# A change to a kernel

A Trainium2 kernel in raw Bass. Each change is traced through the code before it is run; then its result is given, and at the end why.

## The inputs

The reference program's inputs, by name, type and shape:

~~~text
x: float32 [6250, 256]
src: int32 [200000]
dst: int32 [200000]
L0_gnn_W: float32 [256, 256]
L0_gnn_b: float32 [256]
L0_mix_Wqkv: float32 [768, 256]
L0_mix_ln1_g: float32 [256]
L0_mix_ln1_b: float32 [256]
L0_mix_W1: float32 [256, 256]
L0_mix_b1: float32 [256]
L0_mix_W2: float32 [256, 256]
L0_mix_b2: float32 [256]
L0_mix_ln2_g: float32 [256]
L0_mix_ln2_b: float32 [256]
L0_ffn_gate_w: float32 [256, 8]
L0_ffn_gate_b: float32 [8]
L0_ffn_w1: float32 [8, 256, 1024]
L0_ffn_b1: float32 [8, 1024]
L0_ffn_w2: float32 [8, 1024, 256]
L0_ffn_b2: float32 [8, 256]
~~~

## The kernel

This version passes the check below. Parts that the changes do not touch are left out, as marked.

~~~python
from contextlib import ExitStack
import numpy as np
import concourse.bass as bass
from concourse import mybir
ALU = mybir.AluOpType
ACT = mybir.ActivationFunctionType
F32 = mybir.dt.float32
F32R = mybir.dt.float32r
BF16 = mybir.dt.bfloat16
F16 = mybir.dt.float16
I32 = mybir.dt.int32
AX = mybir.AxisListType
P = 128
N = 6250
C = 256
CH = C // P
E = 200000
NBLK = -(-N // P)
# ... lines 19 to 36 left out
NKV = -(-NBLK // KVB)
# ... lines 38 to 69 left out
def wait(eng, sem, value):
    if isinstance(value, int) and value <= 0:
        return
    eng.wait_ge(sem, value)
# ... lines 74 to 81 left out
def build(nc, x, srcR, dstR, dstF, gW, gb, WqkvT, ln1g, ln1b, W1T, b1, W2T, b2, ln2g, ln2b, gateW, gateb,
          w1, fb1, w2, fb2, out):
    feats = nc.dram_tensor("node_features", (NPAD, ROW), F32, kind="Internal").ap()
    with ExitStack() as top:
# ... lines 86 to 92 left out
        ident = sb("ident", [P, P])
# ... lines 94 to 131 left out
        w1t_sb = sb("w1t_sb", [P, CH, C])
# ... lines 133 to 135 left out
        cols = {k: sb("col_" + k, [P, CH]) for k in ("b1", "ln1g", "ln1b")}
# ... lines 137 to 145 left out
def prepare(nc, sb, ps, sem, g):
    (x, dstR, dstF, acc, res, halves, item_chunk, item_dst, place_in, item_block, ncol, rstd, nmr, dinv, headmask,
     ident, col, eps_ln, wq_sb, w1t_sb, w2t_sb, dma_w, consts, v1, sqd) = (g[k] for k in (
        "x", "dstR", "dstF", "acc", "res", "halves", "item_chunk", "item_dst", "place_in", "item_block", "ncol",
        "rstd", "nmr", "dinv", "headmask", "ident", "col", "eps_ln", "wq_sb", "w1t_sb", "w2t_sb", "dma_w",
# ... lines 151 to 166 left out
    with ExitStack() as st:
# ... lines 168 to 245 left out
        def _(sp):
# ... lines 247 to 255 left out
            sp.dma_start(w1t_sb[:], g["W1T"].rearrange("(k p) c -> p k c", p=P)).then_inc(dma_w, 16)
# ... lines 257 to 264 left out
            with nc.allow_non_contiguous_dma("small per-feature columns"):
                for k in ("b1", "ln1g", "ln1b"):
                    sp.dma_start(g["cols"][k][:], g[k].rearrange("(k p) -> p k", p=P)).then_inc(dma_w, 16)
            sp.wait_ge(dma_w, 16 * 13)
        @block.gpsimd
        def _(pool):
# ... lines 271 to 275 left out
            nc.gpsimd.memset(ident[:], 0.0).then_inc(consts, 1)
            pool.wait_ge(consts, 6)
            nc.gpsimd.affine_select(below[:], below[:], [[1, P]], ALU.is_gt, 0.0, 0, -1).then_inc(consts, 1)
            nc.gpsimd.affine_select(ident[:], ident[:], [[-1, P]], ALU.not_equal, 1.0, 0, 1).then_inc(consts, 1)
# ... lines 280 to 526 left out
        def _(s):
            s.wait_ge(consts, 8)
            nc.scalar.activation(spare[:], eps_ln[:], ACT.Sqrt)
            def root(i):
                w = slice(STD[i][0] * GR, STD[i][1] * GR)
                s.wait_ge(stat, w.stop)
                nc.scalar.activation(rstd[:, w], mv[:, w, 1], ACT.Sqrt, bias=eps_ln[:]).then_inc(std_ok, 1)
# ... lines 534 to 572 left out
        def _(t_):
# ... lines 574 to 591 left out
            def transposes(t):
# ... lines 593 to 595 left out
                for b in bs:
                    for a in range(CH):
                        mm = pe.transpose(p_tr[t % 2][:, b % 2 * CH + a, :], res[:, b, a * P:(a + 1) * P], ident[:])
# ... lines 599 to 661 left out
def edges_to_output(nc, sb, ps, sem, g):
    (srcR, dstR, acc, res, node16, item_chunk, item_dst, place_in, item_block, ncol, sqd, rstd, nmr, kvz, ident, col,
     wq_sb, w1t_sb, w2t_sb, dma_w, v1, headmask) = (g[k] for k in (
        "srcR", "dstR", "acc", "res", "halves", "item_chunk", "item_dst", "place_in", "item_block", "ncol", "sqd", "rstd",
        "nmr", "kvz", "ident", "col", "wq_sb", "w1t_sb", "w2t_sb", "dma_w", "v1", "headmask"))
# ... lines 667 to 671 left out
    first_mix = NKV
# ... lines 673 to 691 left out
    with ExitStack() as st:
# ... lines 693 to 703 left out
        x1n = work.take("x1n", [P, C])
        x1r = work.take("x1r", [P, 2, C])
        x1T = work.take("x1T", [P, CH, P])
        gT = work.take("gT", [P, CH, P])
# ... lines 708 to 737 left out
        slot_lo, slot_hi = work.take("slot_lo", [P, RGM], I32), work.take("slot_hi", [P, RGM], I32)
        low_part = work.take("low_part", [P, NS])
        node_f, gone = work.take("node_f", [P, NS]), work.take("gone", [P, NS])
        routed = Space(nc, g["mix_at"], mix_end)
        hbuf_at = -(-routed.at // 32) * 32
        xT = routed.take("xT_r", [P, XT, 2 * CH, P])
        one_hi = routed.take("one_hi_r", [P, 2, RGM, NS], BF16)
        lg, cand, cur = routed.take("lg", G8), routed.take("cand", G8), routed.take("cur", G8)
        routed.at += 2 * 2 * P * 4 - 3 * 4 * RGM * EXP
        assert NBUF * CAPE * 4 <= routed.at - hbuf_at
        hbuf = nc.alloc_sbuf_tensor_at("hbuf", [P, NBUF, CAPE], F32, offset=hbuf_at)
        rows_at = -(-routed.at // 32) * 32
        rows = routed.take("rows", [P, 2, RT, ROW])
        one_lo = nc.alloc_sbuf_tensor_at("one_lo_r", [P, 2, RGM, P], BF16, offset=rows_at)
        node_of = nc.alloc_sbuf_tensor_at("node_of", [P, 2, RGM, 2, NS], BF16, offset=rows_at + 4 * RGM * P)
        assert 4 * RGM * P + 8 * RGM * NS <= 8 * RT * ROW
        edges = Space(nc, g["halves_at"], g["halves_end"])
        w1h, w1l = edges.take("w1h", [P, CH, F], F32R), edges.take("w1l", [P, CH, F], F32R)
        w2raw = edges.take("w2raw", [P, FT, C])
        fb2_b = edges.take("fb2_b", [P, EXP, C])
        xe, yv = edges.take("xe", [P, 2, C]), edges.take("yv", [P, NBUF, C])
        lists = Space(nc, late_at, late_end)
        w1raw = lists.take("w1raw", [P, CH, F])
        bTh, bTl = lists.take("bTh", [P, CH, CAPE], F32R), lists.take("bTl", [P, CH, CAPE], F32R)
        assert 4 * CH * F <= 2 * NBLK * 2 * VI
        nodes = Space(nc, g["nodes_at"], g["nodes_end"])
        hTh, hTl = nodes.take("hTh", [P, FT, RT * P], F32R), nodes.take("hTl", [P, FT, RT * P], F32R)
        w2h, w2l = nodes.take("w2h", [P, FT, C], F32R), lists.take("w2l", [P, FT, C], F32R)
        finite = edges.take("finite", [P, NBUF, C], I32)
        kept, oo = edges.take("kept", [P, NBUF, C]), edges.take("oo", [P, 2, C])
        fbias = edges.take("fbias", [P, 2, C])
        p_b = [ps(f"p_b{i}", [P, 512], st) for i in range(2)]
        p_m = ps("p_m", [P, 512], st)
        p_s = ps("p_s", [P, 512], st)
        p_t = ps("p_t", [P, 4, P], st)
        p_q = ps("p_q", [P, 4, P], st)
        p_nd = ps("p_nd", [P, CH, 2 * P], st)
        p_y = ps("p_y", [P, 512], st)
# ... lines 776 to 782 stand in the diff
        DENSE_AT = 2
        EDGES_AT = 4
        LASTSTEP = (NV + 1) * SPV + X2_AT + 2
        e_t = [p_t, p_q]
        e_f = [*p_b, p_m, p_nd[:].rearrange("p a c -> p (a c)")]
        e_y = [p_s, p_y]
        turned_rows, p_l, p_in, p_map = p_t, p_q[:].rearrange("p a c -> p (a c)"), e_f[3], p_y
        edge_rows, coded_rows, coded, turned_codes, codes_ok = (sem(n, st) for n in (
            "edge_rows", "coded_rows", "coded", "turned_codes", "codes_ok"))
        iota_ok, one_src_ok, one_edge_ok, built, filled = (sem(n, st) for n in (
            "iota_ok", "one_src_ok", "one_edge_ok", "built", "filled"))
        dense_ok, high_moved, moved, sel_ok, combined, added, started, biased, positive_ok = (sem(n, st) for n in (
            "dense_ok", "high_moved", "moved", "sel_ok", "combined", "added", "started", "biased", "positive_ok"))
        kx_ok, kxT_ok, kr_ok, kv_act, k_ok, kvz_st = (sem("k_" + n, st) for n in ("xn", "xnT", "kr", "act", "k", "z"))
        xn_ok, xnT_ok, q_rel, q_exp, qT_ok, den_ok = (sem("m_" + n, st) for n in (
            "xn", "xnT", "qrel", "qexp", "qT", "den"))
        t_mul, t_add, s_st1, var1, roots = (sem("m_" + n, st) for n in (
            "tmul", "tadd", "st1", "var1", "roots"))
        x1n_ok, x1T_ok, gelu_ok = (sem("m_" + n, st) for n in ("x1n", "x1T", "gelu"))
        s_st2, var2, yn_ok, fin = (sem("m_" + n, st) for n in ("st2", "var2", "yn", "fin"))
        ln1b_in, bias_sum, x1_scaled, x1_row, y_sum = (sem("m_" + n, st) for n in (
            "ln1b", "biassum", "x1scaled", "x1row", "ysum"))
        (lg_ok, mean_ps, centred, x2_ok, var_ok, std, cols_ok, turned, xT_ok, l_ps, dv, bn_ok, e_ok, e_act,
         oh_ok, cum, one_lo_ok, one_hi_ok, low_node, high_node, mapped, scaled, slots_ok) = (sem("r_" + n, st) for n in (
            "lg", "mean", "centred", "x2", "var", "std", "cols", "turned", "xT", "lps", "dv", "bn", "e",
            "eact", "oh", "cum", "onelo", "onehi", "lownode", "highnode", "mapped", "scaled", "slots"))
        d_w1, d_w2 = sem("d_w1", st), sem("d_w2", st)
        sent = [sem(f"e_sent{i}", st) for i in range(2)]
        dma_x2 = sem("dma_x2", st)
        (bh_ok, bl_ok, f1_ps, r_ok, hi_ok, lo_ok, f2_ps, pb_ok, y_ok, fin_ok, sign_ok, kept_ok, sum_ok, o_ok,
         w1h_ok, w1l_ok, w2h_ok, w2l_ok) = (sem("e_" + n, st) for n in (
            "bh", "bl", "f1", "r", "hi", "lo", "f2", "pb", "y", "fin", "sign", "kept", "sum", "o", "w1h", "w1l",
            "w2h", "w2l"))
        block = st.enter_context(nc.Block())
        def step_of(q):
            return q * MIX_STEPS // NHALF
        def halves_at(step):
            return [q for q in range(step * NHALF // MIX_STEPS, min((step + 2) * NHALF // MIX_STEPS + 1, NHALF))
                    if step_of(q) == step]
        def steps_by(it, k):
            return step_of(it * PER + k) + 1
        def route_step(j):
            return max(MIX_STEPS + 8 + j * ((NV - MIX_PERIODS) * SPV) // NBLK, (j + 27) * SPV + X2_AT + 1)
        def routes_at(step):
            return [j for j in range(NBLK) if route_step(j) == step]
        def dense_range(j):
            n = SPV - DENSE_AT
            return range(max(j - DENSE_AT, 0) * NBLK // n, max(j - DENSE_AT + 1, 0) * NBLK // n)
        def kv_turned(b):
            return steps_by(b // KVB, b % KVB * KSTEP)
        def kv_made(b):
            return steps_by(b // KVB, b % KVB * KSTEP + 2)
        def kv_summed(b):
            return kv_made(b + 1)
        def x_turned(b):
            return steps_by(first_mix + b, X_AT)
        def queries_made(b):
            return steps_by(first_mix + b, Q_AT)
# ... lines 841 to 847 stand in the diff
            return steps_by(first_mix + b + 2, Y_AT)
        def dyn(tile, b):
            return tile[:, bass.ds(b, 1), 0:C].rearrange("p a c -> p (a c)")
        def size(gi):
            return RB[gi + 1] - RB[gi]
        def blocks(gi):
            return slice(RB[gi], RB[gi + 1])
        def pairs(gi):
            return range(RB[gi] // 2, -(-RB[gi + 1] // 2))
        def blocks_of(t):
            return range(2 * t, min(2 * t + 2, NBLK))
        def nrows(t):
            return P if t < RT - 1 else LASTR
        def halves(e):
            if isinstance(e, int) and e == 0:
                return [(0, 0), (1, 0), (0, 1), (1, 1)] + [(j, h) for j in range(2, FT) for h in range(2)]
            return [(j, h) for j in range(FT) for h in range(2)]
        def both_at(e, j):
            return max(c for c, (i, h) in enumerate(halves(e)) if i == j) + 1
        def w1_piece(w, q):
            n = F * CH // PC
            return w[:, q * n // F, q * n % F:q * n % F + n]
        def w2_piece(w, q):
            return w[:, q * FT // PC:(q + 1) * FT // PC, :]
        def all_experts(eng, expert):
            for e in range(2):
                expert(e, e, True)
            with eng.Fori(1, EXP // 2 - 1) as it:
                for u in range(2):
                    expert(it * 2 + u, u, True)
            expert(EXP - 2, 0, True)
            expert(EXP - 1, 1, False)
        def wait_rows(eng, e, u, t):
            if u == 0:
                wait_apart(eng, gathered[t], e * 8 + 16, dma_fb, 32)
            else:
                rows_of_edges = 16 * (CROWS[t + 1] - CROWS[t]) if t + 1 < len(CROWS) else 0
                wait_apart(eng, arrived[t], e * 8 + 8 + rows_of_edges, dma_fb, 32)
        def load_w1(sp, e):
            sp.dma_start(w1raw[:], w1[bass.ds(e, 1)].rearrange("e (k p) f -> p (e k) f", p=P)).then_inc(d_w1, 16)
# ... lines 888 to 921 left out
                    sp.wait_ge(w2l_ok, e * PC + PC)
                    load_w2(sp, e + 1)
            all_experts(sp, expert)
        @block.gpsimd
        def _(pool):
            nc.gpsimd.iota(iota4[:], [[1, P], [0, IB]], 0, 0, allow_small_or_imprecise_dtypes=True).then_inc(iota_ok, 1)
            def edges_of(q):
                wait(pool, coded_rows, q)
                nc.gpsimd.indirect_dma_start(src_e[:], None, srcR,
                                             bass.IndirectOffsetOnAxis(item_chunk[:, q:q + 1], 0)
                                             ).then_inc(edge_rows, 16)
                nc.gpsimd.indirect_dma_start(dst_e[:], None, dstR,
                                             bass.IndirectOffsetOnAxis(item_chunk[:, q:q + 1], 0)
                                             ).then_inc(edge_rows, 16)
            def finish(c, n):
                if n == 0:
                    pool.wait_ge(yn_ok, c + 1)
                    nc.gpsimd.tensor_tensor(yn[:], yn[:], g["bias_b"]["ln2g"][:], ALU.mult).then_inc(fin, 1)
                if n == 1:
                    pool.wait_ge(fin, c * 3 + 1)
                    nc.gpsimd.tensor_tensor(yn[:], yn[:], g["bias_b"]["ln2b"][:], ALU.add).then_inc(fin, 1)
                if n == 2:
                    pool.wait_ge(fin, c * 3 + 2)
                    nc.gpsimd.tensor_tensor(dyn(res, c), dyn(res, c), yn[:], ALU.add).then_inc(fin, 1)
            def row_scaled(c):
                pool.wait_ge(x1n_ok, c + 1)
                wait(pool, y_sum, c - 1)
                nc.gpsimd.tensor_tensor(x1r[:, c % 2, :], x1n[:], g["bias_b"]["ln1g"][:], ALU.mult
                                        ).then_inc(x1_scaled, 1)
            def row_biased(c):
                pool.wait_ge(x1_scaled, c + 1)
                nc.gpsimd.tensor_tensor(x1r[:, c % 2, :], x1r[:, c % 2, :], g["bias_b"]["b2"][:], ALU.add
                                        ).then_inc(x1_row, 1)
            def step(s):
                T, j = divmod(s, SPV)
                if T % 2 == 1 and j == EDGES_AT and (T + 3) // 2 < NGRP:
                    edges_of((T + 3) // 2)
# ... lines 959 to 969 stand in the diff
                                    ).then_inc(bias_sum, 1)
            for q in range(2):
                edges_of(q)
            pool.wait_ge(bias_sum, 1)
            for n in range(LASTSTEP):
                step(n)
            def load_rows(e):
                for t in range(RT):
                    r, k = nrows(t), e * RT + t
                    nc.gpsimd.indirect_dma_start(
                        rows[0:r, e % 2, t, :], None, feats, bass.IndirectOffsetOnAxis(slot_row[0:r, k:k + 1], 0)
                        ).then_inc((gathered if e % 2 == 0 else arrived)[t], 16)
            pool.wait_ge(slots_ok, 2)
            pool.wait_ge(dma_out, 16 * NFEAT)
            load_rows(0)
            pool.wait_ge(dma_x2, 16 * NX2)
            if CAPE > CAP:
                nc.gpsimd.memset(bTh[:, :, CAP:CAPE].bitcast(F32), 0.0).then_inc(pads, 1)
                nc.gpsimd.memset(bTl[:, :, CAP:CAPE].bitcast(F32), 0.0).then_inc(pads, 1)
            nc.gpsimd.memset(hTh[:, :, CAPE:RT * P].bitcast(F32), 0.0).then_inc(pads, 1)
            nc.gpsimd.memset(hTl[:, :, CAPE:RT * P].bitcast(F32), 0.0).then_inc(pads, 1)
            load_rows(1)
            def store(e, t):
                r, k = nrows(t), e * RT + t
                pool.wait_ge(o_ok, k + 1)
                nc.gpsimd.indirect_dma_start(
                    out, bass.IndirectOffsetOnAxis(slot_node[0:r, k:k + 1], 0), oo[0:r, t % 2, :], None,
                    bounds_check=N - 1, oob_is_err=False).then_inc(sent[t % 2], 16)
            for e in range(EXP):
                for t in range(RT):
                    store(e, t)
                if e + 2 < EXP:
                    load_rows(e + 2)
            for q in range(2):
                pool.wait_ge(sent[q], 16 * EXP * RT // 2)
        @block.tensor
        def _(t_):
            pe = nc.tensor
            t_.wait_ge(dma_w, 16 * NDMA_W)
            def build(n):
                t_.wait_ge(one_src_ok, n + 1)
                t_.wait_ge(one_edge_ok, n + 1)
                wait(t_, filled, n - 1)
                for u in range(IB):
                    mm = pe.matmul(p_b[n % 2][:, u * HI2:(u + 1) * HI2], one_src[:, n % ONER, :, u],
                                   one_edge[:, n % ONER, :, u], start=True, stop=True)
                mm.then_inc(built, 1)
            def dense(k, j):
                for h in dense_range(j):
                    if h == 0:
                        t_.wait_ge(filled, (k + 1) * SPV)
                        wait(t_, moved, k)
                    mm = pe.matmul(p_m[:], adj[:, k % 2, h, :], node16[:, h, :], start=(h == 0), stop=(h == NBLK - 1))
                    if h == NBLK - 1:
                        mm.then_inc(dense_ok, 1)
            def combine(k):
                t_.wait_ge(moved, k + 1)
                t_.wait_ge(sel_ok, 2 * k + 2)
                wait(t_, added, 2 * k)
                t_.wait_ge(codes_ok, min(k // 2 + 2, NGRP))
                for a in range(2):
                    mm = pe.matmul(p_s[:, a * C:(a + 1) * C], sel[:, a, :], rows_v[:], start=True, stop=True)
                mm.then_inc(combined, 1)
            def turn_codes(q):
                t_.wait_ge(coded, 2 * q + 2)
                wait(t_, added, 4 * q - 4)
                for a in range(2):
                    mm = pe.transpose(p_s[:, a * P:(a + 1) * P], code_e[:, a, :], ident[:])
# ... lines 1038 to 1044 stand in the diff
                t_.wait_ge(xnT_ok, b + 1)
                wait(t_, qT_ok, b)
                for m in range(CH):
                    for a in range(CH):
                        pe.matmul(p_q[:, m, :], wq_sb[:, a, m * P:(m + 1) * P], xnT[:, a, :],
                                       start=(a == 0), stop=(a == CH - 1))
            def attention(b):
                t_.wait_ge(qT_ok, b + 1)
                if b == 0:
                    t_.wait_ge(kvz_st, 2 * CH)
                wait(t_, t_mul, b * CH)
                for a in range(CH):
# ... lines 1057 to 1072 stand in the diff
                wait(t_, y_sum, b)
                for a in range(CH):
                    pe.matmul(p_y[:, 0:C], gT[:, a, :], w2t_sb[:, a, :], start=(a == 0), stop=(a == CH - 1))
            def kv_transposes(b):
                t_.wait_ge(kx_ok, b + 1)
                wait(t_, kxT_ok, b)
                for a in range(CH):
                    pe.transpose(p_t[:, a, :], xn[:, 0, a * P:(a + 1) * P], ident[:])
            def kv_products(b):
                t_.wait_ge(kxT_ok, b + 1)
                wait(t_, k_ok, b)
                for a in range(CH):
                    pe.matmul(p_kv, xnT[:, a, :], wq_sb[:, a, C:3 * C], start=(a == 0), stop=(a == CH - 1))
            def kv_sums(b, u, rows, first, last):
                t_.wait_ge(k_ok, b + 1)
                for a in range(CH):
                    pe.matmul(p_kk[a][:, 0:P + 2], kf[0:rows, u, a * P:(a + 1) * P], v1[0:rows, u, a, :],
                                   start=first, stop=last)
            def kv_half(it, k):
                b, part = it * KVB + k // KSTEP, k % KSTEP
                if part == 0 and b < NBLK:
                    kv_transposes(b)
                if part == 2:
                    if 0 < b <= NBLK:
                        kv_sums(b - 1, (b - 1) % 2, LAST if b == NBLK else P, b == 1, b == NBLK)
                    if b < NBLK:
                        kv_products(b)
            def mix_half(it, k):
                b = it - first_mix
                if k == X_AT and b < NBLK:
                    transposes_x(b)
                if k == Q_AT:
                    if 0 <= b - 2 < NBLK:
                        hidden(b - 2)
                    if b < NBLK:
                        queries(b)
# ... lines 1109 to 1114 stand in the diff
                    attention(b)
            def step(s):
                T, j = divmod(s, SPV)
                for q in halves_at(s):
                    it, k = divmod(q, PER)
                    if it < NKV:
                        kv_half(it, k)
                    else:
                        mix_half(it, k)
                if 1 <= T <= NV:
                    dense(T - 1, j)
                if 2 <= T and j == COMBINE_AT:
                    combine(T - 2)
                if T % 2 == 1 and T + 1 < NV and j == TURN_AT:
                    turn_codes((T + 1) // 2)
                for r in routes_at(s):
                    for gi in range(NG - 1):
                        if r == PLACES_AT[gi]:
                            places(gi)
                    route(r)
                if T < NV:
                    build(s)
            def means():
                t_.wait_ge(const3, 1)
                for a in range(CH):
                    mm = pe.matmul(p_in[:, 0:EXP], ones_f[:], gate_sb[:, a, :], start=(a == 0),
                                   stop=(a == CH - 1))
                mm.then_inc(mean_ps, 1)
            def turn(t):
                t_.wait_ge(x2_ok, blocks_of(t)[-1] + 1)
                wait(t_, xT_ok, t)
                for b in blocks_of(t):
                    for a in range(CH):
                        mm = pe.transpose(turned_rows[:, b % 2 * CH + a, :], res[:, b, a * P:(a + 1) * P], ident[:])
                mm.then_inc(turned, 1)
            def logits(t):
                gi = next(i for i in range(NG) if 2 * t < RB[i + 1])
                t_.wait_ge(xT_ok, t + 1)
                if t == 0:
                    t_.wait_ge(centred, CH)
                wait(t_, lg_ok, gi)
                for i, b in enumerate(blocks_of(t)):
# ... lines 1157 to 1203 left out
            def transposes(e, t):
# ... lines 1205 to 1207 left out
                for a in range(CH):
                    mm = pe.transpose(e_t[t % 2][:, a, 0:r], xe[0:r, t % 2, a * P:(a + 1) * P],
                                      ident[0:r, 0:r])
# ... lines 1211 to 1251 left out
            owners(NG - 1)
            assert -(-NH[0] // P) == 4 and RT == 8
            for t in range(4):
                transposes(0, t)
            all_experts(t_, expert)
        @block.scalar
        def _(s):
            s.wait_ge(dma_w, 16 * NDMA_W)
            def key_rows(b):
                if b > 0:
                    s.wait_ge(built, kv_turned(b - 1))
                nc.scalar.activation(xn[:, 0, :], dyn(res, b), ACT.Identity, scale=rstd[:, bass.ds(b, 1)],
                                     bias=nmr[:, bass.ds(b, 1)]).then_inc(kx_ok, 1)
            def keys_turned(b):
                s.wait_ge(built, kv_turned(b))
                if b > 0:
                    s.wait_ge(built, kv_made(b - 1))
                nc.scalar.copy(xnT[:], p_t[:, 0:CH, :]).then_inc(kxT_ok, 1)
                if b + 1 < NBLK:
                    key_rows(b + 1)
            def keys(b, u):
                s.wait_ge(built, kv_made(b))
                wait(s, kv_act, b * 2)
                nc.scalar.activation(kr[:], p_kv[:, 0:C], ACT.Relu, scale=-1.0).then_inc(kr_ok, 1)
                wait(s, k_ok, b - 1)
                if b > 1:
                    s.wait_ge(built, kv_summed(b - 2))
                nc.scalar.copy(v1[:, u, :, 0:P], p_kv[:, C:2 * C].rearrange("p (a c) -> p a c", a=CH)
                               ).then_inc(kv_act, 1)
                s.wait_ge(kr_ok, b + 1)
                nc.scalar.activation(ke[:, u, :], kr[:], ACT.Exp, scale=-1.0).then_inc(kv_act, 1)
            def normalised_t(c):
                s.wait_ge(roots, c * NEWTON + NEWTON)
                if c > 0:
                    s.wait_ge(built, x1_turned(c - 1))
                    s.wait_ge(x1_scaled, c)
                nc.scalar.activation(x1n[:], att[:].rearrange("p a c -> p (a c)"), ACT.Identity, scale=r12[:, 0:1],
                                     bias=nm12[:, 0:1]).then_inc(x1n_ok, 1)
# ... lines 1290 to 1302 stand in the diff
                nc.scalar.activation(yn[:], yn[:], ACT.Identity, scale=r12[:, 1:2], bias=nm12[:, 1:2]
                                     ).then_inc(yn_ok, 1)
            def x_normalised(b):
                if b > 1:
                    s.wait_ge(built, x_turned(b - 2))
                wait(s, t_add, b - 1)
                nc.scalar.activation(xn[:, b % 2, :], dyn(res, b), ACT.Identity, scale=rstd[:, bass.ds(b, 1)],
                                     bias=nmr[:, bass.ds(b, 1)]).then_inc(xn_ok, 1)
            def x_transposed(b):
                s.wait_ge(built, x_turned(b))
                if b > 0:
                    s.wait_ge(built, queries_made(b - 1))
                nc.scalar.copy(xnT[:], p_t[:, 0:CH, :]).then_inc(xnT_ok, 1)
            def queries(b):
                s.wait_ge(built, queries_made(b))
                wait(s, q_exp, b)
                nc.scalar.activation(qr[:], p_q[:, 0:CH, :], ACT.Relu, scale=-1.0).then_inc(q_rel, 1)
                s.wait_ge(q_rel, b + 1)
                wait(s, qT_ok, b)
                nc.scalar.activation(qe[:], qr[:], ACT.Exp, scale=-1.0).then_inc(q_exp, 1)
            def kv_half(it, k):
                b, part = divmod(it * PER + k, KSTEP)
                if part == 0 and 0 < b <= NBLK:
                    keys(b - 1, (b - 1) % 2)
                if part == 1 and b < NBLK:
                    keys_turned(b)
                if part == 0 and b == NBLK + 1:
                    s.wait_ge(built, kv_turned(NBLK - 1))
# ... lines 1331 to 1349 stand in the diff
                nc.scalar.copy(adj[:, n // SPV % 2, :, n % SPV * 2 * IB:(n % SPV + 1) * 2 * IB]
                               .rearrange("p h (u r) -> p h u r", r=2),
                               p_b[n % 2][:, 0:IB * HI2].rearrange("p (u h r) -> p h u r", u=IB, r=2)).then_inc(filled, 1)
            def move(k):
                s.wait_ge(dense_ok, k + 1)
                wait(s, combined, k)
                nc.scalar.activation(rows_v[:], p_m[:, 0:C], ACT.Copy, scale=float(1 << UNIT_EXP)).then_inc(high_moved, 1)
            def codes_out(q):
                s.wait_ge(turned_codes, q + 1)
                nc.scalar.copy(codes[:, q % 2], p_s[:, 0:2 * P].rearrange("p (a i) -> p a i", a=2)).then_inc(codes_ok, 1)
            def copy(t):
                k = len(blocks_of(t)) * CH
                s.wait_ge(turned, t + 1)
                wait(s, l_ps, 2 * (t - XT + 1))
                nc.scalar.copy(xT[:, t % XT, 0:k], turned_rows[:, 0:k, :]).then_inc(xT_ok, 1)
            def node_low(gi):
                q, k = gi % 2, size(gi)
                s.wait_ge(one_hi_ok, gi + 1)
                wait(s, mapped, gi - 1)
                m = k - 1 if gi == NG - 1 else k
                nc.scalar.activation(node_of[:, q, 0:m, 0, :], one_hi[:, q, 0:m, :], ACT.Copy, scale=node_lo[:, 0:1]
                                     ).then_inc(low_node, 1)
                if m < k:
                    nc.scalar.activation(node_of[:, q, m:k, 0, :], one_hi[:, q, m:k, :], ACT.Copy,
                                         scale=node_lo[:, NBLK - 1:NBLK]).then_inc(low_node, 1)
            def root(gi):
                k = size(gi)
                s.wait_ge(var_ok, gi + 1)
                nc.scalar.activation(sdg[:, 0:k], veps[:, 0:k], ACT.Sqrt).then_inc(std, 1)
            def exponent(gi):
                q, k = gi % 2, size(gi)
                s.wait_ge(e_ok, gi + 1)
                nc.scalar.activation(ex[:, q, 0:k], ex[:, q, 0:k], ACT.Exp).then_inc(e_act, 1)
            def scale(t):
                for b in blocks_of(t):
                    s.wait_ge(bn_ok, b + 1)
                    s.wait_ge(turned, t + 1)
                    nc.scalar.activation(res[:, b, 0:C], res[:, b, 0:C], ACT.Copy, scale=dinv[:, b:b + 1]
                                         ).then_inc(scaled, 1)
            def normalise(e, u, t):
# ... lines 1390 to 1392 left out
                nc.scalar.activation(xe[0:r, t % 2, :], rows[0:r, u, t, 0:C], ACT.Identity,
                                     scale=rows[0:r, u, t, C + 1:C + 2], bias=rows[0:r, u, t, C:C + 1]
# ... lines 1395 to 1421 left out
            def expert(e, u, more):
                for c, (j, h) in enumerate(halves(e)):
                    wait_apart(s, f1_ps, e * 2 * FT + c + 1, dma_fb, 32)
                    wait_apart(s, lo_ok, e * FT + max(j - NBUF + 1, 0), dma_fb, 32)
                    nc.scalar.activation(hbuf[:, j % NBUF, h * NH[0]:h * NH[0] + NH[h]], e_f[c % 4][:, 0:NH[h]],
                                         ACT.Relu, bias=fb1_sb[:, bass.ds(e, 1), j]).then_inc(r_ok, 1)
# ... lines 1428 to 1516 left out
        def _(v):
# ... lines 1518 to 1579 left out
            def queries(b):
                v.wait_ge(q_exp, b + 1)
                if b > 0:
                    v.wait_ge(built, attended(b - 1))
                nc.vector.scalar_tensor_tensor(qT[:], p_q[:, 0:CH, :], 0.0, qe[:], ALU.max, ALU.add
                                               ).then_inc(qT_ok, 1)
            def attention(b, n):
                if n == 0:
                    v.wait_ge(built, attended(b))
                    nc.vector.tensor_scalar(den[:], p_nd[:, :, P:P + P // DH], EPS_ATTN, None, ALU.add
                                            ).then_inc(den_ok, 1)
                    v.wait_ge(den_ok, 2 * b + 1)
                    nc.vector.reciprocal(den[:], den[:]).then_inc(den_ok, 1)
                if n == 1:
                    v.wait_ge(den_ok, 2 * b + 2)
                    wait(v, x1n_ok, b)
                    for a in range(CH):
                        heads = "p (h d) -> p h d"
                        nc.vector.tensor_tensor(att[:, a, :].rearrange(heads, d=DH),
                                                p_nd[:, a, 0:P].rearrange(heads, d=DH),
                                                den[:, a, :].rearrange("p (h d) -> p h d", d=1)
                                                .broadcast_to([P, P // DH, DH]), ALU.mult).then_inc(t_mul, 1)
                if n == 2:
                    v.wait_ge(t_mul, b * CH + CH)
                    t2 = att[:].rearrange("p a c -> p (a c)")
                    nc.vector.tensor_tensor(t2, t2, xn[:, b % 2, :], ALU.add).then_inc(t_add, 1)
# ... lines 1606 to 1612 left out
            def norm2(b, n):
                if n == 0:
# ... lines 1615 to 1617 left out
                    V.tensor_tensor(yn[:], p_y[:, 0:C], x1r[:, b % 2, :], ALU.add).then_inc(y_sum, 1)
                    v.wait_ge(y_sum, b + 1)
# ... lines 1620 to 1623 left out
            def both_roots(it, i):
                c = it - first_mix - 1
# ... lines 1626 to 1639 left out
                                           ).then_inc(roots, 1)
                elif i % 3 == 2:
                    V.tensor_tensor(t, w, r, ALU.mult).then_inc(roots, 1)
                elif i % 3 == 0:
                    V.scalar_tensor_tensor(t, t, -0.5, r, ALU.mult, ALU.mult).then_inc(roots, 1)
                else:
                    V.scalar_tensor_tensor(r, t, 1.5, r, ALU.add, ALU.mult).then_inc(roots, 1)
            def keys_of(b, u):
                v.wait_ge(kv_act, b * 2 + 2)
                if b > 1:
                    v.wait_ge(built, kv_summed(b - 2))
                nc.vector.scalar_tensor_tensor(kf[:, u, :], p_kv[:, 0:C], 0.0, ke[:, u, :], ALU.max, ALU.add
                                               ).then_inc(k_ok, 1)
            def kv_half(it, k):
                b, part = divmod(it * PER + k, KSTEP)
                if part == 1 and 0 < b <= NBLK:
                    keys_of(b - 1, (b - 1) % 2)
            def keys_summed():
                v.wait_ge(built, kv_summed(NBLK - 1))
                for a in range(CH):
                    nc.vector.tensor_tensor(kvz[:, a, 0:P], p_kk[a][:, 0:P], headmask[:], ALU.mult).then_inc(kvz_st, 1)
                    nc.vector.tensor_scalar(kvz[:, a, P:P + P // DH],
                                            headmask[:].rearrange("p (h d) -> p h d", d=DH)[:, :, 0],
                                            p_kk[a][:, P:P + 1], None, ALU.mult).then_inc(kvz_st, 1)
            def mix_half(it, k):
                b = it - first_mix
                if b == 0 and k == 0:
                    keys_summed()
                if 0 <= b - 1 < NBLK:
                    for n, at in enumerate((2, 2, 3)):
                        if k == at:
                            attention(b - 1, n)
                    for n, at in enumerate((3, 3)):
                        if k == at:
                            norm1(b - 1, n)
                if 0 <= b - 3 < NBLK:
                    for n, at in enumerate((1, 1)):
                        if k == at:
# ... lines 1678 to 1686 stand in the diff
                ins.then_inc(dv, 1)
            def chained():
                v.wait_ge(dv, n[0])
            def over_e(a, k):
                return a.rearrange("p (b e) -> p b e", e=1).broadcast_to([P, k, EXP])
            def over_b(a, k):
                return a.rearrange("p (b e) -> p b e", b=1).broadcast_to([P, k, EXP])
            def over(a, k, m):
                return a.rearrange("p (b e) -> p b e", e=1).broadcast_to([P, k, m])
            def counts(k, m):
                return col[:, 0:m].rearrange("p (b e) -> p b e", b=1).broadcast_to([P, k, m])
            def x2(b):
                v.wait_ge(added, 2 * min(b + 26, NV))
                v.wait_ge(fin, 3 * b + 3)
                V.scalar_tensor_tensor(acc[:, b % ACCR, :], acc[:, b % ACCR, :], 0.0, ncol[:], ALU.max, ALU.mult
                                       ).then_inc(positive_ok, 1)
                v.wait_ge(positive_ok, b + 1)
                V.scalar_tensor_tensor(res[:, b, 0:C], res[:, b, 0:C], sqd[:, b:b + 1], acc[:, b % ACCR, :], ALU.mult, ALU.add
                                       ).then_inc(x2_ok, 1)
            def stats(gi, b):
                v.wait_ge(x2_ok, b + 1)
                V.bn_stats(stt[:, gi % 2, b - RB[gi], :], res[:, b, 0:C]).then_inc(bn_ok, 1)
            def mean(gi, b):
                v.wait_ge(bn_ok, b + 1)
                chain(V.bn_aggr(mvg[:, gi % 2, b - RB[gi], :], stt[:, gi % 2, b - RB[gi], :]))
            def normal(gi, i):
                q, k, w = gi % 2, size(gi), blocks(gi)
                r, mv, ve, t = inv[:, 0:k], mvg[:, q, 0:k], veps[:, 0:k], tmp[:, 0:k]
                if i == 0:
                    chained()
                    V.scalar_tensor_tensor(ve, deg2[:, w], EPS, mv[:, :, 1], ALU.mult, ALU.add).then_inc(var_ok, 1)
                if i == 1:
                    v.wait_ge(std, gi + 1)
                    chain(V.reciprocal(r, sdg[:, 0:k]))
                if i == 2:
                    v.wait_ge(var_ok, gi + 1)
                    chained()
# ... lines 1724 to 1983 left out
def kernel(**inputs):
# ... lines 1985 to 1992 left out
    given = {
# ... lines 1994 to 1999 left out
        "W1T": a["L0_mix_W1"].T, "b1": a["L0_mix_b1"], "W2T": a["L0_mix_W2"].T, "b2": a["L0_mix_b2"],
# ... lines 2001 to 2012 left out
~~~

## The check

Each version is built for the chip and then run in the instruction-level simulator with its race detector on. The run must end, and the outputs must be finite and agree with the reference within bounds. A version can fail by a data race, a semaphore race, a deadlock, NaN or inf, wrong values, a read of memory that it has not written, or a refusal by the build. The simulator fills memory that was never written with NaN and refuses most reads of bytes that still belong to an earlier tile. The race detector takes semaphore waits and drains, with what follows from them, as order. Queue order serves between TensorE's matmuls and transposes, except in the row-tile case below; on another engine it does not order a compute instruction's write after an earlier compute instruction's read, whatever the distance. It also counts as data races, when nothing orders them, two engines on one PSUM bank and 32-partition quadrant, reads included; two matmuls from different row tiles of one tiling mode into one bank and quadrant; and two Pool instructions in which different Q7 cores both read or both write the same 16 partitions, the cores being counted from each operand's start partition. A wait on an engine's compute instruction covers its earlier compute instructions. Most reads of SBUF or PSUM bytes last written under another tensor's name are refused, padding included.

## Change 1, to the kernel above

~~~diff
--- before.py
+++ after.py
@@ -776,7 +776,7 @@
         p_kv = p_q[:].rearrange("p a c -> p (a c)")
         p_kk = [p_nd[:].rearrange("p a c -> p (a c)"), p_y[:]]
         KSTEP = PER // KVB
-        X_AT, Q_AT, Y_AT, A_AT = 0, 4, 9, 11
+        X_AT, Q_AT, Y_AT, T_AT, A_AT = 0, 4, 10, 11, 11
         NEWTON = 2 + 3 * 3 + 1
         MIX_STEPS = MIX_PERIODS * SPV
         MOVE_AT, SEL_AT, START_AT, COMBINE_AT, ADD_AT, X2_AT, TURN_AT, COPY_AT, CODE_AT = 0, 2, 4, 5, 7, 8, 9, 11, 13
@@ -841,7 +841,7 @@
         def attended(b):
             return steps_by(first_mix + b, A_AT)
         def x1_turned(b):
-            return steps_by(first_mix + b + 1, Y_AT)
+            return steps_by(first_mix + b + 1, T_AT)
         def hidden_made(b):
             return steps_by(first_mix + b + 2, Q_AT)
         def output_made(b):
@@ -959,11 +959,11 @@
                 for q in halves_at(s):
                     it, k = divmod(q, PER)
                     c = it - first_mix - 1
-                    if 0 <= c - 2 < NBLK and 7 <= k < 10:
-                        finish(c - 2, k - 7)
-                    if k == 9 and 0 <= c < NBLK:
+                    if 0 <= c - 2 < NBLK and k >= 9:
+                        finish(c - 2, k - 9)
+                    if k == 10 and 0 <= c < NBLK:
                         row_scaled(c)
-                    if k == 10 and 0 <= c < NBLK:
+                    if k == 11 and 0 <= c < NBLK:
                         row_biased(c)
             pool.wait_ge(ln1b_in, 16)
             nc.gpsimd.tensor_tensor(g["bias_b"]["b2"][:], g["bias_b"]["b2"][:], x1r[:, 1, :], ALU.add
@@ -1038,7 +1038,7 @@
                 mm.then_inc(turned_codes, 1)
             def transposes_x(b):
                 t_.wait_ge(xn_ok, b + 1)
-                wait(t_, x1T_ok, (b - 1) * CH)
+                wait(t_, xnT_ok, b)
                 for a in range(CH):
                     pe.transpose(p_t[:, a, :], xn[:, b % 2, a * P:(a + 1) * P], ident[:])
             def queries(b):
@@ -1057,16 +1057,14 @@
                     pe.matmul(p_nd[:, a, 0:P + P // DH], qT[:, a, :], kvz[:, a, :], start=True, stop=True)
             def transposes_x1(b):
                 t_.wait_ge(x1n_ok, b + 1)
-                t_.wait_ge(xnT_ok, min(b + 2, NBLK))
                 wait(t_, gelu_ok, b * CH)
                 for a in range(CH):
-                    pe.transpose(p_t[:, a, :], x1n[:, a * P:(a + 1) * P], ident[:])
+                    pe.transpose(p_t[:, CH + a, :], x1n[:, a * P:(a + 1) * P], ident[:])
             def hidden(b):
                 t_.wait_ge(x1T_ok, b * CH + CH)
-                t_.wait_ge(xnT_ok, min(b + 3, NBLK))
                 for m in range(CH):
                     for a in range(CH):
-                        pe.matmul(p_t[:, m, :], w1t_sb[:, a, m * P:(m + 1) * P], x1T[:, a, :],
+                        pe.matmul(p_t[:, CH + m, :], w1t_sb[:, a, m * P:(m + 1) * P], x1T[:, a, :],
                                        start=(a == 0), stop=(a == CH - 1))
             def output(b):
                 t_.wait_ge(gelu_ok, b * CH + CH)
@@ -1109,6 +1107,7 @@
                 if k == Y_AT:
                     if 0 <= b - 2 < NBLK:
                         output(b - 2)
+                if k == T_AT:
                     if 0 <= b - 1 < NBLK:
                         transposes_x1(b - 1)
                 if k == A_AT and b < NBLK:
@@ -1290,13 +1289,13 @@
             def x1_transposed(c):
                 s.wait_ge(built, x1_turned(c))
                 for a in range(CH):
-                    nc.scalar.activation(x1T[:, a, :], p_t[:, a, :], ACT.Identity,
+                    nc.scalar.activation(x1T[:, a, :], p_t[:, CH + a, :], ACT.Identity,
                                          scale=g["cols"]["ln1g"][:, a:a + 1], bias=g["cols"]["ln1b"][:, a:a + 1]
                                          ).then_inc(x1T_ok, 1)
             def gelu(c):
                 s.wait_ge(built, hidden_made(c))
                 for a in range(CH):
-                    nc.scalar.activation(gT[:, a, :], p_t[:, a, :], ACT.Gelu, bias=g["cols"]["b1"][:, a:a + 1]
+                    nc.scalar.activation(gT[:, a, :], p_t[:, CH + a, :], ACT.Gelu, bias=g["cols"]["b1"][:, a:a + 1]
                                          ).then_inc(gelu_ok, 1)
             def normalised_y(c):
                 s.wait_ge(roots, (c + 2) * NEWTON + NEWTON)
@@ -1331,19 +1330,19 @@
                     x_normalised(0)
             def mix_half(it, k):
                 b = it - first_mix
+                if k == 0 and 0 <= b - 2 < NBLK:
+                    x1_transposed(b - 2)
                 if k == 1 and b < NBLK:
                     x_transposed(b)
                 if k == 5 + 2 * (b % 2) and 0 <= b - 2 < NBLK:
                     gelu(b - 2)
                 if k == 7 - 2 * (b % 2) and b < NBLK:
                     queries(b)
-                if k == 6 and 0 <= b - 3 < NBLK:
+                if k == 8 and 0 <= b - 3 < NBLK:
                     normalised_y(b - 3)
-                if k == 8 and 0 <= b - 1 < NBLK:
+                if k == 9 and 0 <= b - 1 < NBLK:
                     normalised_t(b - 1)
-                if k == 10 and 0 <= b - 1 < NBLK:
-                    x1_transposed(b - 1)
-                if k == 11 and b + 1 < NBLK:
+                if k == 10 and b + 1 < NBLK:
                     x_normalised(b + 1)
             def fill(n):
                 s.wait_ge(built, n + 1)
@@ -1678,9 +1677,9 @@
                             norm2(b - 3, n)
                 if 0 <= b - 1 < NBLK + 2:
                     for i in range(NEWTON):
-                        if k == 4 + i // 6:
+                        if k == 4 + i // 4:
                             both_roots(it, i)
-                if k == 10 and b < NBLK:
+                if k == 9 and b < NBLK:
                     queries(b)
             def chain(ins):
                 n[0] += 1
~~~

### Trace

1. The hunks in order.
 - Constants: `Y_AT` 9 to 10, new `T_AT` = 11, `A_AT` stays 11.
 - `x1_turned` is now built on `T_AT`.
 - Pool: `finish` at k 9, 10, 11; `row_scaled` at 10; `row_biased` at 11 (`yn`, `x1r`, `x1n`).
 - TensorE `transposes_x`: the wait on `x1T_ok` becomes one on `xnT_ok`; it writes `p_t[:, 0:2]`.
 - TensorE `transposes_x1` and `hidden`: both lose their `xnT_ok` waits and write `p_t[:, 2:4]`.
 - TensorE `mix_half`: `transposes_x1` moves to `T_AT`.
 - ScalarE: `x1_transposed` and `gelu` read `p_t[:, 2:4]`.
 - ScalarE `mix_half`: `x1_transposed` moves to k = 0 of the next iteration; `normalised_y` 8, `normalised_t` 9, `x_normalised` 10.
 - VectorE: `both_roots` four per half, `queries` at 9.

2. VectorE roots. `NEWTON = 2 + 3 * 3 + 1` = 12. `4 + i // 4` puts i = 0..3 at k 4, 4..7 at 5 and 8..11 at 6. ScalarE `normalised_y` at 8 and `normalised_t` at 9 wait on `roots` after that. The last index, 11, falls at k 6, so no root is dropped.

3. Pool. k = 9, 10, 11 gives `finish` n = 0, 1, 2, with `PER` taken as 12, as the old k == 11 use suggests (its line is left out). `row_scaled(c)` waits `x1n_ok >= c + 1`, set at ScalarE k 9. The next `normalised_t` waits `x1_scaled >= c`, so `x1n` is not overwritten early. `row_biased` waits `x1_scaled`. `finish` and the x1 row work on different tiles, and each dependent Pool step waits on its semaphore. Closed.

4. Does the move of the turns make a cycle? TensorE at k 11 of iteration b needs `x1n_ok >= b` (ScalarE k 9) and `qT_ok >= b + 1` (VectorE k 9, itself after ScalarE `queries` at 5 or 7). ScalarE k 0 of the next iteration needs `built >= x1_turned`. TensorE at k 0 there needs only `xn_ok` from k 10 of the iteration before and an old `xnT_ok`. TensorE k 4 needs `x1T_ok` from ScalarE k 0 and, for `queries`, `xnT_ok` from k 1. Every edge points to an earlier half. The gap from `normalised_t` to the x1 turn grew from one half (8 to 9) to two (9 to 11). No cycle shows in the printed lines.

5. Bytes of `p_t`. `ps("p_t", [P, 4, P], st)` with `CH` = 2: 4 × 128 fp32 = 2048 bytes per partition, exactly one bank. Indices `CH + a` are 2 and 3, inside the tile. The two halves are disjoint in columns, but share one bank in all four quadrants. The Trainium skill's PSUM page says TensorE writing and ScalarE reading one bank and quadrant collide even at disjoint columns. So an order between every TensorE write and ScalarE read of `p_t` is still required; splitting columns removes only the data overlap.

6. Does anything order `hidden(b-2)` against `x_transposed(b)`? Take b = 5, iteration `first_mix + 5`. ScalarE: k 0 `x1_transposed(3)` reads slots 2, 3 and raises `x1T_ok` to 8; k 1 `x_transposed(5)` reads `p_t[:, 0:CH, :]` and raises `xnT_ok` to 6. TensorE at k 4: `hidden(3)` waits `t_.wait_ge(x1T_ok, b * CH + CH)` = 8, then writes slots 2, 3. The removed line would have waited `xnT_ok >= min(6, 49)` = 6. The value 8 on `x1T_ok` comes from the instruction before the copy, so it does not cover the copy. `queries(5)` does wait `xnT_ok >= 6`, but `mix_half` issues it after `hidden`.

7. Could `filled` supply that order? TensorE at step s has passed `build(s-1)`, whose `wait(t_, filled, n - 1)` asks for s - 2 fills, that is fills 0..s-3. `x_transposed(5)` waits `built >= x_turned(5)`, the step of k 0 plus one. If k 4 lies two steps after k 0 (s = s0 + 2), the fills waited for end at s0 - 1, which do not need ScalarE to have finished a copy that itself follows build s0. If both fell in one step, `hidden` would precede that step's build and the copy would follow it; four halves staying in one step on every iteration is not plausible. The ScalarE `step` body and `MIX_PERIODS` are left out, so a chance closing by a later fill cannot be computed, but no printed line gives one.

8. Second place: `transposes_x(b)` against `x1_transposed(b-2)`. TensorE at k 0 for b = 5 waits `xn_ok >= 6`, set by `x_normalised(5)` at k 10 of the previous iteration, and `xnT_ok >= 5`, set by `x_transposed(4)` at its k 1. Both ScalarE instructions come before `x1_transposed(3)` at k 0 now. The old wait, `(b - 1) * CH` = 8 on `x1T_ok`, is exactly the one removed. With k 11 in step s - 1 and k 0 in step s, ScalarE may read as soon as `built` reaches s, while TensorE goes straight on to write slots 0, 1 of the same bank. `filled` covers only fills to s - 3, before build s - 1. When k 11 and k 0 share a step, the transposes precede that step's build and are ordered before the read; so this pair is exposed at iterations whose boundary is also a step boundary.

9. Remaining `p_t` pairs. `transposes_x1(b-1)` at k 11 waits `x1n_ok >= b`, set at ScalarE k 9, after `x_transposed(b)` at 1 and `gelu(b-2)` at 5 or 7; a wait on a ScalarE instruction covers its earlier ones. `gelu` against the next `transposes_x` is covered by `xn_ok` from k 10. `gelu` reads after `hidden_made`. These close.

10. The first two mixing iterations have no `hidden` and no `x1_transposed`; b = 2 brings the first of both, `x1_transposed(0)` with `transposes_x(2)` and `hidden(0)` with `x_transposed(2)`. The data stay right in value, since the columns are disjoint and the consumers wait. Deadlock, NaN and a build refusal found no support. The strongest finding is the bank conflict of step 6, with step 8 beside it: the deletions treat disjoint columns as independence while the bank is shared. The forecast is a data race on the bank of `p_t` between TensorE and ScalarE.

Verdict before the run: it fails with a data race (chance of passing: 6 in 100).

### Result

The version failed with a data race.

~~~text
PsumBankConflict: PSUM bank conflict (core 0): Activation READ(p_t) and the earlier PE WRITE(p_t) both use PSUM bank 4, partitions 0-31, and nothing orders them: the earlier instruction is PE instruction #1946 and engine Activation is only synchronized with PE instructions through #1944.
Prior Instruction I-5564 :  PE Matmult out=[dt.float32@p_t_set+128:[[512, 128], [1, 128]]] in=[dt.float32@ident_set:[[128, 128], [1, 128]], dt.float32@xn_m_1520_set+128:[[512, 128], [1, 128]]] start_tensor_calc=True stop_tensor_calc=True is_transpose=True tile_size=(128, 128) tile_position=(0, 0) 
Current Instruction I-21293 : ACT Activation wait:S[built]>=199 out=[dt.float32@x1T_1534_set:[[256, 128], [1, 128]]] in=[dt.float32@p_t_set+256:[[512, 128], [1, 128]], dt.float32@col_ln1b_set:[[2, 128], [1, 1]], dt.float32@col_ln1g_set:[[2, 128], [1, 1]], 0] func=ActivationFunctionType.Identity  update:S[m_x1T]++1
~~~

## Trying a fix

Step 8 found it: the Activation READ behind `built`>=199 is `x1_transposed`, synchronized through #1944; PE #1946 is `transposes_x` on bank 4. Moving `x1_transposed` behind `x_transposed` at k 1 orders this pair: `built` covers the turn.

~~~diff
--- before.py
+++ after.py
@@ -1331,8 +1331,8 @@
             def mix_half(it, k):
                 b = it - first_mix
-                if k == 0 and 0 <= b - 2 < NBLK:
-                    x1_transposed(b - 2)
                 if k == 1 and b < NBLK:
                     x_transposed(b)
+                if k == 1 and 0 <= b - 2 < NBLK:
+                    x1_transposed(b - 2)
                 if k == 5 + 2 * (b % 2) and 0 <= b - 2 < NBLK:
                     gelu(b - 2)
~~~

`x_transposed(b)` already waits for the build after `transposes_x(b)`, so the following x1 read is ordered too. `hidden(b - 2)` waits on `x1T_ok`, now raised after the copy. The next `transposes_x` is covered by `xn_ok` from k 10. No wait is added, and k 1 still precedes TensorE's k 4, so a new deadlock is unlikely. Left-out VectorE waits are the remaining risk. Chance of passing: 88 in 100.

The patched version passed the check.

The run confirms that the patched order passes; it was not run on a chip. The swap cures the reported race and adds no wait. It also raises `x1T_ok` after the copy of step 6, a pair which no run reported. It gives up one half: the x1 read moves from k 0 to k 1 and now follows the x copy. No run tested the two pairs apart, and the forecast named left-out VectorE waits as open.

## Why change 1 failed

The deciding rule is the check's: two engines on one PSUM bank and 32-partition quadrant need an order, whatever the columns, reads included. Before the change, `wait(t_, x1T_ok, (b - 1) * CH)` held `transposes_x` behind the x1 read, which ran at half 10, and an `xnT_ok` wait held `hidden` behind the x copy.

A chip is exposed too: the PSUM page measured TensorE writes against ScalarE reads at disjoint columns of one bank and quadrant as collisions with wrong reads when they overlap in time. This kernel was not run on one.

The trace in hindsight. The forecast was right, and step 8 decided it.

Step 10 puts first the pair that the run did not report where it says "The strongest finding is the bank conflict of step 6": the pair reported is step 8's. Step 6's pair was ordered already, by `build`'s wait on `filled`: k 4 lies at least three steps after k 1, so that wait covers a fill that ScalarE issues after the copy. Step 10 is also false for a chip where it says "The data stay right in value": a read that collides there returns mostly wrong data, even at disjoint columns.

Step 3 took `PER` as 12 from the old `k == 11` use, since the line that sets it is left out, and step 7's "is not plausible" is a guess about halves per step. Step 5's statement, that disjoint columns of one bank do not separate two engines, is borne out by the checker's message.

To carry over. When PSUM users are split into disjoint columns of one bank, keep an order between every cross-engine pair that shares a 32-partition quadrant. After moving a reader to a later half, check that the next writer waits for that reader, or that the reader waits for that writer.
